# Residual rows prefetched during the expert stage, and the final weighted sum with its input and output transfers unrolled over all batches

A Trainium2 kernel in raw Bass, reviewed for correctness before it was run.

## The reference

~~~python
import numpy as np
import jax
import jax.numpy as jnp
def _softmax(x, axis=-1):
    return jax.nn.softmax(x, axis=axis)
def _gelu(x):
    return jax.nn.gelu(x, approximate=True)
def _silu(x):
    return jax.nn.silu(x)
def _sigmoid(x):
    return jax.nn.sigmoid(x)
def _layernorm(x, axis=-1, eps=1e-05):
    m = jnp.mean(x, axis=axis, keepdims=True)
    v = jnp.var(x, axis=axis, keepdims=True)
    return (x - m) / jnp.sqrt(v + eps)
def _scatter_add(tgt, idx, src, axis=0):
    return tgt.at[idx].add(src)
def _segment_sum(src, seg, n):
    return jax.ops.segment_sum(src, seg, n)
kernel_name = 'mk_xattn_ffn_d1_seqx_r4_7cbf67'
def setup_inputs(seed: int=0):
    np.random.seed(seed)
    _w = jnp.asarray
    def _rec_inputs():
        import jax
        import jax.numpy as jnp
        _rk = jax.random.key(seed)
        x = -0.0002928 + 1 * jax.random.normal(jax.random.fold_in(_rk, 1), (32, 256, 256), jnp.float32)
        _lenS = 256 - jax.random.randint(jax.random.fold_in(_rk, 7), (32,), 0, max(1, 256 // 4) + 1, jnp.int32)
        _lenS2 = 256 - jax.random.randint(jax.random.fold_in(_rk, 8), (32,), 0, max(1, 256 // 4) + 1, jnp.int32)
        _ctx_1024P = jax.random.normal(jax.random.fold_in(_rk, 11), (32, 16, 256), jnp.float32)
        _ctx_1024c = jax.random.dirichlet(jax.random.fold_in(_rk, 511), 0.3 * jnp.ones((16,), jnp.float32), (32, 256))
        _ctx_1024t = jnp.einsum('bsk,bkd->bsd', _ctx_1024c, _ctx_1024P)
        _ctx_1024t = _ctx_1024t * jax.lax.rsqrt(jnp.mean(jnp.square(_ctx_1024t)) + 1e-12) * 0.953939
        ctx_1024 = -1.39393e-06 + 0.999914 * (_ctx_1024t + 0.3 * jax.random.normal(jax.random.fold_in(_rk, 611), (32, 256, 256), jnp.float32))
        return (x, ctx_1024)
    x, ctx_1024 = _rec_inputs()
    def _L0_xattn_setup():
        import jax, jax.numpy as jnp
        import numpy as np
        B, N, QD, CD, H, DH = (2, 512, 256, 256, 8, 64)
        INNER = H * DH
        SCALE = DH ** (-0.5)
        def _split_heads(t):
            b, n, _ = t.shape
            return t.reshape(b, n, H, DH).transpose(0, 2, 1, 3)
        key = jax.random.key(seed)
        ks = jax.random.split(key, 11)
        s = lambda fan: 1.0 / np.sqrt(fan)
        return {'x': jax.random.normal(ks[0], (B, N, QD), jnp.float32), 'context': jax.random.normal(ks[1], (B, N, CD), jnp.float32), 'Wq1': jax.random.normal(ks[2], (QD, INNER), jnp.float32) * s(QD), 'Wk1': jax.random.normal(ks[3], (QD, INNER), jnp.float32) * s(QD), 'Wv1': jax.random.normal(ks[4], (QD, INNER), jnp.float32) * s(QD), 'Wq2': jax.random.normal(ks[5], (CD, INNER), jnp.float32) * s(CD), 'Wk2': jax.random.normal(ks[6], (CD, INNER), jnp.float32) * s(CD), 'Wv2': jax.random.normal(ks[7], (CD, INNER), jnp.float32) * s(CD), 'alpha_attn': jnp.zeros((), jnp.float32), 'Wout': jax.random.normal(ks[8], (INNER, QD), jnp.float32) * s(INNER), 'bout': jnp.zeros((QD,), jnp.float32)}
    _L0_xattn_all = _L0_xattn_setup()
    _L0_xattn_in = {k: v for k, v in _L0_xattn_all.items() if k in ('Wq1', 'Wk1', 'Wv1', 'Wq2', 'Wk2', 'Wv2', 'alpha_attn', 'Wout', 'bout')}
    del _L0_xattn_all
    def _L0_ffn_setup():
        import jax, jax.numpy as jnp
        import numpy as np
        N_EXPERTS = 16
        TOP_K = 4
        HIDDEN = 256
        INTER = 128
        B, S = (2, 256)
        key = jax.random.key(seed)
        k1, k2, k3, k4, k5 = jax.random.split(key, 5)
        return {'hidden_states': jax.random.normal(k1, (B, S, HIDDEN), dtype=jnp.float32), 'gate_w': jax.random.normal(k2, (N_EXPERTS, HIDDEN), dtype=jnp.float32) * 0.02, 'w1': jax.random.normal(k3, (N_EXPERTS, HIDDEN, INTER), dtype=jnp.float32) * 0.02, 'w3': jax.random.normal(k4, (N_EXPERTS, HIDDEN, INTER), dtype=jnp.float32) * 0.02, 'w2': jax.random.normal(k5, (N_EXPERTS, INTER, HIDDEN), dtype=jnp.float32) * 0.02}
    _L0_ffn_all = _L0_ffn_setup()
    _L0_ffn_in = {k: v for k, v in _L0_ffn_all.items() if k in ('gate_w', 'w1', 'w3', 'w2')}
    del _L0_ffn_all
    return {'x': x, 'ctx_1024': ctx_1024, 'L0_xattn_Wq1': _L0_xattn_in['Wq1'], 'L0_xattn_Wk1': _L0_xattn_in['Wk1'], 'L0_xattn_Wv1': _L0_xattn_in['Wv1'], 'L0_xattn_Wq2': _L0_xattn_in['Wq2'], 'L0_xattn_Wk2': _L0_xattn_in['Wk2'], 'L0_xattn_Wv2': _L0_xattn_in['Wv2'], 'L0_xattn_alpha_attn': _L0_xattn_in['alpha_attn'], 'L0_xattn_Wout': _L0_xattn_in['Wout'], 'L0_xattn_bout': _L0_xattn_in['bout'], 'L0_ffn_gate_w': _L0_ffn_in['gate_w'], 'L0_ffn_w1': _L0_ffn_in['w1'], 'L0_ffn_w3': _L0_ffn_in['w3'], 'L0_ffn_w2': _L0_ffn_in['w2']}
def reference(x, ctx_1024, L0_xattn_Wq1, L0_xattn_Wk1, L0_xattn_Wv1, L0_xattn_Wq2, L0_xattn_Wk2, L0_xattn_Wv2, L0_xattn_alpha_attn, L0_xattn_Wout, L0_xattn_bout, L0_ffn_gate_w, L0_ffn_w1, L0_ffn_w3, L0_ffn_w2):
    import jax
    import jax.numpy as jnp
    def _L0_xattn_ref(x, context, Wq1, Wk1, Wv1, Wq2, Wk2, Wv2, alpha_attn, Wout, bout):
        import jax, jax.numpy as jnp
        import numpy as np
        B, N, QD, CD, H, DH = (2, 512, 256, 256, 8, 64)
        INNER = H * DH
        SCALE = DH ** (-0.5)
        def _split_heads(t):
            b, n, _ = t.shape
            return t.reshape(b, n, H, DH).transpose(0, 2, 1, 3)
        q1 = _split_heads(x @ Wq1)
        k1 = _split_heads(x @ Wk1)
        v1 = _split_heads(x @ Wv1)
        q2 = _split_heads(context @ Wq2)
        k2 = _split_heads(context @ Wk2)
        v2 = _split_heads(context @ Wv2)
        sim1 = jnp.einsum('bhid,bhjd->bhij', q2, k1) * SCALE
        attn1 = jax.nn.softmax(sim1, axis=-1)
        out1 = jnp.einsum('bhij,bhjd->bhid', attn1, v1)
        sim2 = jnp.einsum('bhid,bhjd->bhij', q1, k2) * SCALE
        attn2 = jax.nn.softmax(sim2, axis=-1)
        out2 = jnp.einsum('bhij,bhjd->bhid', attn2, v2)
        alpha = jax.nn.sigmoid(alpha_attn)
        out = out1 * alpha + out2 * (1.0 - alpha)
        out = out.transpose(0, 2, 1, 3).reshape(out.shape[0], out.shape[2], INNER)
        return out @ Wout + bout
    def _L0_ffn_ref(hidden_states, gate_w, w1, w3, w2):
        import jax, jax.numpy as jnp
        import numpy as np
        N_EXPERTS = 16
        TOP_K = 4
        HIDDEN = 256
        INTER = 128
        B, S = (2, 256)
        b, s, h = hidden_states.shape
        x = hidden_states.reshape(-1, h)
        logits = jnp.einsum('th,eh->te', x, gate_w)
        probs = jax.nn.softmax(logits, axis=-1)
        topk_w, topk_idx = jax.lax.top_k(probs, TOP_K)
        topk_w = topk_w / jnp.sum(topk_w, axis=-1, keepdims=True)
        one_hot = (topk_idx[..., None] == jnp.arange(N_EXPERTS)).astype(topk_w.dtype)
        scores = jnp.einsum('tk,tke->te', topk_w, one_hot)
        g = jnp.einsum('th,ehi->tei', x, w1)
        u = jnp.einsum('th,ehi->tei', x, w3)
        act = jax.nn.silu(g) * u
        expert_out = jnp.einsum('tei,eih->teh', act, w2)
        out = jnp.einsum('teh,te->th', expert_out, scores)
        return out.reshape(b, s, h)
    x = x + _L0_xattn_ref(_layernorm(x, axis=-1), ctx_1024, L0_xattn_Wq1, L0_xattn_Wk1, L0_xattn_Wv1, L0_xattn_Wq2, L0_xattn_Wk2, L0_xattn_Wv2, L0_xattn_alpha_attn, L0_xattn_Wout, L0_xattn_bout)
    x = x + _L0_ffn_ref(_layernorm(x, axis=-1), L0_ffn_gate_w, L0_ffn_w1, L0_ffn_w3, L0_ffn_w2)
    return x
_drawn_inputs = setup_inputs
def setup_inputs(seed=0):
    import zlib
    import numpy as np
    out = dict(_drawn_inputs(seed))
    spreads = {'L0_xattn_bout': (0.0, 0.1)}
    factors = {'L0_ffn_gate_w': 8.0, 'L0_ffn_w1': 8.0, 'L0_ffn_w3': 8.0, 'L0_ffn_w2': 8.0}
    for name, (base, spread) in spreads.items():
        noise = np.random.default_rng([zlib.crc32(name.encode()), seed]).standard_normal(out[name].shape)
        drawn = base * np.exp(spread * noise) if base else spread * noise
        out[name] = jnp.asarray(drawn.astype(out[name].dtype))
    for name, factor in factors.items():
        out[name] = (out[name] * factor).astype(out[name].dtype)
    return out
~~~

## The kernel before

This version passed the check below.

Parts that the change does not touch are left out, as marked.

~~~python
import math
from contextlib import ExitStack
import concourse.bass as bass
from concourse import mybir
F32 = mybir.dt.float32
F32R = mybir.dt.float32r
U32 = mybir.dt.uint32
I32 = mybir.dt.int32
BF16 = mybir.dt.bfloat16
ALU = mybir.AluOpType
ACT = mybir.ActivationFunctionType
AX = mybir.AxisListType
P = 128
TOP_K = 4
EPS = 1e-5
HEAD_DIM = 64
def wait_alone(eng, sem, count):
    eng.wait_ge(sem, count)
    eng.nop(nofuse=True)
def flat(ap):
    names = " ".join("abcd"[:len(ap.shape) - 1])
    return ap.rearrange(f"p {names} -> p ({names})")
def spread(ap, axis, shape):
    return ap.unsqueeze(axis).to_broadcast(shape)
def wait(eng, sem, count):
    if isinstance(count, int) and count <= 0:
        return
    eng.wait_ge(sem, count)
def xattn_moe_kernel(nc, x, ctx, Wq1, Wk1, Wv1, Wq2, Wk2, Wv2, alpha_attn, Wout, bout,
                     gate_w, w1, w3, w2, out):
    B, S, D = x.shape
    INNER = Wq1.shape[1]
    E, _, I = w1.shape
    KT = D // P
    ST = S // P
    PAIRS = INNER // P
    STEPS = 2 * PAIRS
    PROJS = 6 * INNER * KT // 512
    LOWS = PROJS * 2 // 3
    SCALE = HEAD_DIM ** -0.5
    TOKENS = B * S
    TT = TOKENS // P
    GROUP = 2 * P
    REGION = TOKENS + GROUP
    ROW = D + 4
    GROUPS = TOKENS * TOP_K // GROUP + E
    MOST = TOKENS // GROUP
    DUMP = TOKENS * TOP_K
    PIECE = KT * INNER
    LOADS = 8
    TC = -(-GROUPS // P)
    assert S == 2 * P and D == 2 * P and INNER == 4 * P and I == P and B >= 4 and B % 4 == 0
    assert math.frexp(SCALE)[0] == 0.5
    assert GROUPS % LOADS == 0 and GROUPS >= 3 * LOADS
    ROUTER_STEPS = 20
    x_rows = nc.dram_tensor("x_rows", [E * REGION + E * GROUP, ROW], F32, kind="Internal").ap()
    y_rows = nc.dram_tensor("y_rows", [DUMP + 2 * E * GROUP, D], F32, kind="Internal").ap()
    mid_rows = nc.dram_tensor("mid_rows", [TOKENS, D], F32, kind="Internal").ap()
    group_table = nc.dram_tensor("group_table", [2, TC * P], I32, kind="Internal").ap()
    with ExitStack() as stack:
        def sb(name, shape, dt=F32, stack=stack):
            return stack.enter_context(nc.sbuf_tensor(name, shape, dt))
        def ps(name, shape, dt=F32, stack=stack):
            return stack.enter_context(nc.psum_tensor(name, shape, dt))
        def sem(name):
            return stack.enter_context(nc.semaphore(name))
        PROJ = [Wq2, Wk2, Wv2, Wk1, Wq1, Wv1]
        wgu_hi = sb("wgu_hi", [P, E, KT, 2, I], F32R)
        wdn_hi = sb("wdn_hi", [P, E, D], F32R)
        wgate = sb("wgate", [P, KT, 2, E], F32R)
        wout = sb("wout", [P, PAIRS, D])
        bias = sb("bias", [P, D])
        ident = sb("ident", [P, P])
        before = sb("before", [P, P], BF16)
        ones = sb("ones", [P, P], BF16)
        share = sb("share", [P, TT, TOP_K])
        al = sb("al", [P, 2])
        alphas = sb("alphas", [P, 2])
# ... lines 79 to 81 left out
        base = sb("base", [P, E])
        target = sb("target", [P, ST, TOP_K])
        table_row = sb("table_row", [1, 2, TC * P], I32)
        fills = sb("fills", [P, MOST])
        tri = sb("tri", [P, E, E])
        group_no = sb("group_no", [P, TC])
        with ExitStack() as a:
            qT = [[sb(f"qT{d}_{part}", [P, PAIRS, S], F32R, a) for part in ("hi", "lo")] for d in range(2)]
            kT = [[sb(f"kT{d}_{part}", [P, PAIRS, S], F32R, a) for part in ("hi", "lo")] for d in range(2)]
            wp = [sb("wp_hi", [P, 6, KT, INNER], F32R, a), sb("wp_lo", [P, 6, KT, INNER], F32R, a)]
            gate_rows = sb("gate_rows", [E, D], stack=a)
            val = [sb(f"val{d}", [P, ST, INNER], stack=a) for d in range(2)]
            rows = sb("rows", [P, ST, D], stack=a)
            rowsT = [[sb(f"rowsT{i}_{part}", [P, KT, S], F32R, a) for part in ("hi", "lo")] for i in range(2)]
            x_in = sb("x_in", [P, ST, D], stack=a)
            x_res = sb("x_res", [P, ST, D], stack=a)
            x_mid = sb("x_mid", [P, ST, D], stack=a)
            probs = [sb(f"probs{i}", [P, 2, ST, S], stack=a) for i in range(2)]
            probsT = sb("probsT", [P, 2, ST, S], stack=a)
            attnT = sb("attnT", [P, PAIRS, S], stack=a)
            moeT = [sb("moeT_hi", [P, KT, S], F32R, a), sb("moeT_lo", [P, KT, S], F32R, a)]
            routed = sb("routed", [P, ST, TOP_K, ROW], stack=a)
            middle_slots = [sb(f"middle_slot{i}", [P, PIECE], stack=a)[:, :] for i in range(2)]
            pad_target = sb("pad_target", [P, 2 * E, 2], I32, a)
            small = lambda name, shape, dt=F32: sb(name, shape, dt, a)
            nmx, sums, inv = ([small(f"{n}{i}", [P, 4]) for i in range(2)] for n in ("nmx", "sums", "inv"))
            stats = small("stats", [P, ST, 6])
            mv = small("mv", [P, ST, 2])
            ve = small("ve", [P, ST])
            rstd = small("rstd", [P, ST])
            lmax = small("lmax", [P, ST])
            lexp = small("lexp", [P, ST, E])
            lsum = small("lsum", [P, ST, E])
            pexp = small("pexp", [P, ST, E])
            top = small("top", [P, ST, 8])
            topi = small("topi", [P, ST, 8], U32)
            topf = small("topf", [P, ST, TOP_K])
            tsum = small("tsum", [P, ST])
            trec = small("trec", [P, ST])
            onehot = small("onehot", [P, ST, TOP_K, E])
            chosen = small("chosen", [P, ST, E])
            chosen_b = small("chosen_b", [P, ST, E], BF16)
            place = small("place", [P, ST, E])
            slotf = small("slotf", [P, ST, TOP_K])
            slot_i = small("slot_i", [P, ST, TOP_K], I32)
        with ExitStack() as later:
            late_slots = [sb(f"late_slot{i}", [P, PIECE], stack=later)[:, :] for i in range(E // 2 + E // 4)]
            wgu_lo = sb("wgu_lo", [P, E, KT, 2, I], F32R, later)
            wdn_lo = sb("wdn_lo", [P, E, D], F32R, later)
            wgu = [wgu_hi, wgu_lo]
            wdn = [wdn_hi, wdn_lo]
            xg = [sb(f"xg{i}", [P, 2, ROW], stack=later) for i in range(LOADS)]
            xgT = [[sb(f"xgT_hi{i}", [P, 2, KT, P], F32R, later), sb(f"xgT_lo{i}", [P, 2, KT, P], F32R, later)]
                   for i in range(2)]
            gated = [sb(f"gated{i}", [P, 2, I], stack=later) for i in range(2)]
            actT = [[sb(f"actT_hi{i}", [P, 2, P], F32R, later), sb(f"actT_lo{i}", [P, 2, P], F32R, later)]
                    for i in range(2)]
            y_out = [sb(f"y_out{i}", [P, 2, D], stack=later) for i in range(4)]
            plan = lambda name, shape, dt=F32: sb(name, shape, dt, later)
            count = plan("count", [P, E])
            over = plan("over", [P, E, MOST])
            ngroups = plan("ngroups", [P, E])
            trin = plan("trin", [P, E, E])
            ends = plan("ends", [P, E])
            past = plan("past", [P, TC, E])
            pastn = plan("pastn", [P, TC, E])
            texp = plan("texp", [P, TC])
            tstart = plan("tstart", [P, TC])
            trow = plan("trow", [P, TC])
            table = plan("table", [P, 2, TC], I32)
            base_i = plan("base_i", [P, E], I32)
        with ExitStack() as last:
            y_in = [sb(f"y_in{i}", [P, ST, TOP_K, D], stack=last) for i in range(4)]
            z = [sb(f"z{i}", [P, ST, D], stack=last) for i in range(4)]
        with ExitStack() as a:
            p_s = ps("p_s", [P, 4, 2 * S], stack=a)
            p_pt = ps("p_pt", [P, 2, 2 * S], stack=a)
            p_av = ps("p_av", [P, 2 * S], stack=a)
            p_x = ps("p_x", [P, 2 * S], stack=a)
        p_xt = ps("p_xt", [P, 2, 2, KT, P])
        p_gu = ps("p_gu", [P, 2, 2, 2 * I])
        p_at = ps("p_at", [P, 2, 512])
        p_y = ps("p_y", [P, 2, 2, D])
        sems = {}
        def new(*names):
            for n in names:
                sems[n] = sem(n)
            return [sems[n] for n in names] if len(names) > 1 else sems[names[0]]
        LATE_SLOTS = len(late_slots)
        early_in = [sem(f"early_in{i}") for i in range(4)]
        middle_in = [sem(f"middle_in{i}") for i in range(2)]
        late_in = [sem(f"late_in{i}") for i in range(LATE_SLOTS)]
        wout_in = new("wout_in")
        const_in, x_landed, ctx_landed, mid_stored, rows_sent, pads_sent = new(
            "const_in", "x_landed", "ctx_landed", "mid_stored", "rows_sent", "pads_sent")
        table_out, table_in = new("table_out", "table_in")
        xg_in = [sem(f"xg_in{i}") for i in range(LOADS)]
        y_sent = [sem(f"y_sent{i}") for i in range(4)]
        y_back = [sem(f"y_back{i}") for i in range(4)]
        out_stored = [sem(f"out_stored{i}") for i in range(4)]
        consts_set, al_set, early_hi, early_lo, middle_hi, late_lo, gate_t, gate_hi, gate_lo = new(
            "consts_set", "al_set", "early_hi", "early_lo", "middle_hi", "late_lo", "gate_t", "gate_hi", "gate_lo")
        ctx_t, x_t, rowsT_hi, rowsT_lo, proj_done, proj_out = new(
            "ctx_t", "x_t", "rowsT_hi_set", "rowsT_lo_set", "proj_done", "proj_out")
        proj_lo = new("proj_lo")
        scores_done, nmx_set, exp_done, inv_set, normed_p = new(
            "scores_done", "nmx_set", "exp_done", "inv_set", "normed_p")
        pt_done, pt_out_a, pt_out_b, av_done, attn_out, outp_done, mid_set = new(
            "pt_done", "pt_out_a", "pt_out_b", "av_done", "attn_out", "outp_done", "mid_set")
        stats_set, mv_set, ve_set, rstd_set, ln1_set, ln2_set, x_res_set = new(
            "stats_set", "mv_set", "ve_set", "rstd_set", "ln1_set", "ln2_set", "x_res_set")
        moe_t, moeT_hi, moeT_lo, logits_done, logits_read, router_step, router_exp, places_done, copies_set = new(
            "moe_t", "moeT_hi_set", "moeT_lo_set", "logits_done", "logits_read", "router_step", "router_exp",
            "places_done", "copies_set")
        plan_step = new("plan_step")
        xg_t, xgT_hi, xgT_lo, gu_done, tanh_done, gate_step, act_set, act_t, actT_hi, actT_lo, down_done, y_set = new(
            "xg_t", "xgT_hi_set", "xgT_lo_set", "gu_done", "tanh_done", "gate_step", "act_set", "act_t",
            "actT_hi_set", "actT_lo_set", "down_done", "y_set")
        z_step = new("z_step")
        x_dram = x.rearrange("b (t p) d -> b p t d", p=P)
        ctx_dram = ctx.rearrange("b (t p) d -> b p t d", p=P)
        out_dram = out.rearrange("b (t p) d -> b p t d", p=P)
        mid_dram = mid_rows.rearrange("(b t p) d -> b p t d", t=ST, p=P)
        y_dram = y_rows[0:DUMP, :].rearrange("(b t p k) d -> b p t k d", t=ST, p=P, k=TOP_K)
        early_slots = [flat(t) for t in (probs[0][:, :, :, :], probs[1][:, :, :, :], probsT[:, :, :, :], attnT[:, :, :])]
        def gate_up_source(e, slot):
# ... lines 208 to 212 left out
        EARLY = len(PROJ)
        QUERIES = (0, 4)
        LOAD_ORDER = (0, 1, 4, 3, 5, 2)
# ... lines 216 to 228 left out
        MIDDLE = len(middle)
        late = []
        for e in range(0, E, 2):
            v = late_slots[len(late)]
            late.append((v, gate_up_source(e, v), flat(wgu_hi[:, e:e + 2, :, :, :]), flat(wgu_lo[:, e:e + 2, :, :, :])))
        for e in range(0, E, 4):
            v = late_slots[len(late)]
            late.append((v, down_source(e, v), flat(wdn_hi[:, e:e + 4, :]), flat(wdn_lo[:, e:e + 4, :])))
        LATE = len(late)
# ... lines 238 to 243 left out
        N_CONST = 3
        EARLY_BEFORE = {0: (0, 1, 2), 3: (3,), 2: (4,), 8: (5,)}
        MIDDLE_BEFORE = {0: {9: 0, 10: 1, 1: 2, 4: 3}, 1: {3: 8, 8: 9, 9: 10, 1: 11}}
        MIDDLE_STEPS = {3: 4, 4: 5, 5: 6, 6: 7}
        assert EARLY == 6 and MIDDLE == 12 and STEPS == 8
        ORDER = (0, 3, 2, 8, 6, 9, 10, 11, 1, 7, 4, 5)
        LOW_ORDER = tuple(n for n in ORDER if n not in (4, 5, 10, 11))
# ... lines 251 to 256 left out
        def proj_bank(n):
            if n < 6:
                return p_s[:, (0, 2, 1, 3, 0, 1)[n], :]
            return (p_x[:, :], p_s[:, 3, :], p_s[:, 2, :], p_pt[:, 0, :], p_av[:, :], p_pt[:, 1, :])[n - 6]
        block = stack.enter_context(nc.Block())
        def stage_a(eng, body):
            body(-1, True, False, False, False)
            body(0, True, True, False, False)
            body(1, True, True, True, False)
            with eng.Fori(2, B - 1) as b:
                body(b, True, True, True, True)
            body(B - 1, False, True, True, True)
            body(B, False, False, True, True)
            body(B + 1, False, False, False, True)
        def stage_b(eng, body, before=0, after=3):
            for j in range(-before, LOADS):
                body(j, j % LOADS)
            with eng.Fori(1, GROUPS // LOADS - 1) as q:
                for r in range(LOADS):
                    body(LOADS * q + r, r)
            for j in range(GROUPS - LOADS, GROUPS + after):
                body(j, j % LOADS)
        def exists(j):
            return not isinstance(j, int) or 0 <= j < GROUPS
        def pad(eng, row, n, groups):
            to = x_rows[bass.ds(row, groups * GROUP), :].rearrange("(n p) d -> p n d", p=P)
            eng.dma_start(to[:, :, 0:D], spread(bias[:, :], 1, [P, 2 * groups, D])).then_inc(pads_sent, 16)
            eng.dma_start(to[:, :, D:D + 1].bitcast(I32), flat(pad_target[:, n:n + groups, :]).unsqueeze(2),
# ... lines 285 to 290 left out
        def _(sp):
# ... lines 292 to 307 left out
            def iteration(b, load, store):
# ... lines 309 to 311 left out
                if store:
                    sp.wait_ge(mid_set, b)
                    sp.dma_start(mid_dram[b - 1], x_mid[:, :, :]).then_inc(mid_stored, 16)
                if load:
                    sp.wait_ge(ln1_set, b + 1)
# ... lines 317 to 324 left out
            pad(sp, E * REGION, E, E)
            with sp.Fori(1, B - 1) as b:
                iteration(b, True, True)
            iteration(B - 1, False, True)
            sp.wait_ge(outp_done, B)
            for n in range(LATE):
                load_piece(late, n, late_in)
            iteration(B, False, True)
            sp.wait_ge(plan_step, 15)
            sp.dma_start(group_table.rearrange("v (c p) -> p v c", p=P), table[:, :, :],
                         allow_slow_non_contiguous=True).then_inc(table_out, 16)
            pad_experts(sp, range(0, E, 2))
            sp.wait_ge(table_out, 16)
            sp.dma_start(table_row[:, :, :], group_table.rearrange("(a v) n -> a v n", a=1)).then_inc(table_in, 16)
            sp.wait_ge(rows_sent, 16 * ST * TOP_K * B)
            sp.wait_ge(pads_sent, 32 * (E + 1))
            sp.wait_ge(table_in, 16)
            def load_group(j, r):
                row = sp.value_load(table_row[0:1, 0, bass.ds(j, 1)], min_val=0, max_val=E * REGION + (E - 1) * GROUP)
                sp.dma_start(xg[r][:, :, 0:D + 1],
                             x_rows[bass.ds(row, GROUP), 0:D + 1].rearrange("(n p) d -> p n d", p=P)).then_inc(xg_in[r], 16)
            for r in range(LOADS):
                load_group(r, r)
            with sp.Fori(1, GROUPS // LOADS) as q:
                for r in range(LOADS):
                    wait_alone(sp, xg_t, LOADS * (q - 1) + r + 1)
                    sp.wait_ge(y_sent[r % 4], 32 * (2 * q + r // 4 - 1))
                    load_group(LOADS * q + r, r)
            for i in range(4):
                sp.wait_ge(y_sent[i], 32 * (GROUPS // 4))
            sp.wait_ge(mid_stored, 16 * B)
            for r in range(4):
                sp.dma_start(y_in[r][:, :, :, :], y_dram[r]).then_inc(y_back[r], 16)
                sp.dma_start(z[r][:, :, :], mid_dram[r]).then_inc(y_back[r], 16)
            if B > 4:
                with sp.Fori(1, B // 4) as q:
                    for r in range(4):
                        sp.wait_ge(out_stored[r], 16 * q)
                        sp.dma_start(y_in[r][:, :, :, :], y_dram[4 * q + r]).then_inc(y_back[r], 16)
                        sp.dma_start(z[r][:, :, :], mid_dram[4 * q + r]).then_inc(y_back[r], 16)
        @block.gpsimd
        def _(pool):
            for t in (ident, before, ones, routed):
                v = t[tuple([slice(None)] * len(t.shape))]
                pool.memset(v, 1.0 if t is ones or t is before else 0.0).then_inc(consts_set, 1)
            pool.wait_ge(consts_set, 4)
            pool.affine_select(out=ident[:, :], in_=ident[:, :], compare_op=ALU.not_equal, fill=1.0,
                               base=0, pattern=[[-1, P]], channel_multiplier=1).then_inc(consts_set, 1)
            pool.affine_select(out=before[:, :], in_=before[:, :], compare_op=ALU.is_gt, fill=0.0,
                               base=0, pattern=[[1, P]], channel_multiplier=-1).then_inc(consts_set, 1)
            pool.iota(pad_target[:, :, :], [[GROUP, 2 * E], [P, 2]], base=DUMP, channel_multiplier=1).then_inc(consts_set, 1)
            pool.memset(mhalf[:, :], -0.5).then_inc(consts_set, 1)
            for t, pattern, start, mult in (
                    (expert[:, :], [[1, E]], 0, 0),
                    (region[:, :], [[REGION, E]], 0, 0),
                    (base[:, :], [[REGION, E]], 0, 0),
                    (target[:, :, :], [[P * TOP_K, ST], [1, TOP_K]], 0, TOP_K),
                    (fills[:, :], [[GROUP, MOST]], 0, 0),
                    (tri[:, :, :], [[1, E], [-1, E]], 0, 0),
                    (group_no[:, :], [[P, TC]], 0, 1)):
                pool.iota(t, pattern, base=start, channel_multiplier=mult,
                          allow_small_or_imprecise_dtypes=True).then_inc(consts_set, 1)
            pool.wait_ge(const_in, 16 * N_CONST)
# ... lines 388 to 390 left out
            def send(i):
                t, k = i // TOP_K, i % TOP_K
                pool.indirect_dma_start(x_rows, bass.IndirectOffsetOnAxis(ap=slot_i[:, t, k:k + 1], axis=0),
                                        routed[:, t, k, :], None).then_inc(rows_sent, 16)
            def normalise(b, u):
# ... lines 396 to 401 left out
            def iteration(b, nxt, cur, prev, old):
# ... lines 403 to 406 left out
                if old:
                    wait_alone(pool, router_step, ROUTER_STEPS * (b - 1))
                    wait_alone(pool, copies_set, b - 1)
                    for i in range(ST * TOP_K):
                        send(i)
                if cur:
# ... lines 413 to 423 left out
            def return_group(j, r):
                if exists(j):
                    wait_alone(pool, y_set, j + 1)
                    for i in range(2):
                        pool.indirect_dma_start(
                            y_rows, bass.IndirectOffsetOnAxis(ap=xg[r][:, i, D:D + 1].bitcast(I32), axis=0),
                            y_out[r % 4][:, i, :], None).then_inc(y_sent[r % 4], 16)
            stage_b(pool, return_group, after=0)
        @block.scalar
        def _(act):
# ... lines 434 to 545 left out
            def copies(m, t):
                act.wait_ge(ln2_set, m + 1)
                ins = act.copy(routed[:, t, 1:TOP_K, 0:D], spread(routed[:, t, 0, 0:D], 1, [P, TOP_K - 1, D]))
                if t == ST - 1:
                    ins.then_inc(copies_set, 1)
            stage_a(act, iteration)
            act.wait_ge(plan_step, 15)
            pad_experts(act, range(1, E, 2))
            def group(j, r):
                if exists(j - 1):
                    i = (r + 1) % 2
                    act.wait_ge(gu_done, j)
                    wait(act, act_t, j - 2)
                    act.activation(gated[i][:, :, :], p_gu[:, i, :, 0:I], ACT.Tanh, scale=0.5).then_inc(tanh_done, 1)
                if exists(j - 2):
                    i = r % 2
                    act.wait_ge(act_t, j - 1)
                    wait(act, down_done, j - 3)
                    act.copy(flat(actT[i][0][:, :, :]), p_at[:, i, 0:2 * P]).then_inc(actT_hi, 1)
                if exists(j - 3):
                    i, o = (r + 1) % 2, (r + 1) % 4
                    act.wait_ge(down_done, j - 2)
                    wait(act, y_sent[o], 8 * (j - 3 - o))
                    act.copy(flat(y_out[o][:, :, :]), flat(p_y[:, i, :, :])).then_inc(y_set, 1)
                if exists(j + 1):
                    i = (r + 1) % 2
                    act.wait_ge(xg_t, j + 2)
                    wait(act, gu_done, j)
                    act.copy(flat(xgT[i][0][:, :, :, :]), flat(p_xt[:, i, :, :, :])).then_inc(xgT_hi, 1)
            stage_b(act, group, before=1, after=3)
            for r in range(4):
                act.wait_ge(z_step, ST * TOP_K * (r + 1))
                act.dma_start(out_dram[r], z[r][:, :, :]).then_inc(out_stored[r], 16)
            if B > 4:
                with act.Fori(1, B // 4) as q:
                    for r in range(4):
                        act.wait_ge(z_step, ST * TOP_K * (4 * q + r + 1))
                        act.dma_start(out_dram[4 * q + r], z[r][:, :, :]).then_inc(out_stored[r], 16)
            for r in range(4):
                act.wait_ge(out_stored[r], 16 * (B // 4))
        @block.vector
        def _(dve):
            dve.wait_ge(al_set, 1)
            dve.tensor_scalar(alphas[:, 0:1], al[:, 1:2], 0.5, 0.5, ALU.mult, ALU.add).then_inc(al_set, 1)
            dve.tensor_scalar(alphas[:, 1:2], al[:, 1:2], -0.5, 0.5, ALU.mult, ALU.add).then_inc(al_set, 1)
            dve.wait_ge(gate_hi, 1)
            dve.tensor_tensor(wgate[:, :, 1, :], p_x[:, 0:KT * E].rearrange("p (k e) -> p k e", k=KT),
                              wgate[:, :, 0, :].bitcast(F32), ALU.subtract).then_inc(gate_lo, 1)
            dve.wait_ge(consts_set, 15)
            def probsT_out(b, u):
                dve.wait_ge(pt_done, 2 * (STEPS * b + u) + 2)
                wait(dve, av_done, STEPS * b + u)
                dve.tensor_copy(flat(probsT[:, 1, :, :]), p_pt[:, 1, :]).then_inc(pt_out_b, 1)
            def norm_stats(n, src):
                for t in range(ST):
                    last = dve.bn_stats(stats[:, t, :], src[:, t, :])
                last.then_inc(stats_set, 1)
                wait_alone(dve, stats_set, n)
                for t in range(ST):
                    last = dve.bn_aggr(mv[:, t, :], stats[:, t, :])
                last.then_inc(mv_set, 1)
                dve.wait_ge(mv_set, n)
                dve.tensor_scalar(ve[:, :], mv[:, :, 1], EPS, None, ALU.add).then_inc(ve_set, 1)
            def norm_apply(n, src, dst, done):
                dve.wait_ge(rstd_set, n)
                for t in range(ST):
                    last = dve.tensor_scalar(dst(t), src[:, t, :], mv[:, t, 0:1], rstd[:, t:t + 1],
                                             ALU.subtract, ALU.mult)
                last.then_inc(done, 1)
            def read_logits(m):
                step = ROUTER_STEPS * m
# ... lines 617 to 619 left out
                dve.wait_ge(router_step, step + 1)
                dve.tensor_reduce(lmax[:, :], lsum[:, :, :], AX.X, ALU.max).then_inc(router_step, 1)
                dve.wait_ge(router_step, step + 2)
                dve.tensor_tensor(lexp[:, :, :], lsum[:, :, :], spread(lmax[:, :], 2, [P, ST, E]),
                                  ALU.subtract).then_inc(logits_read, 1)
            def router_top(m):
                step = ROUTER_STEPS * m
                wait_alone(dve, router_exp, m + 1)
                for t in range(ST):
                    dve.max(top[:, t, :], pexp[:, t, :]).then_inc(router_step, 1)
                dve.wait_ge(router_step, step + 4)
                dve.tensor_reduce(tsum[:, :], top[:, :, 0:TOP_K], AX.X, ALU.add).then_inc(router_step, 1)
                for t in range(ST):
                    dve.max_index(topi[:, t, :], top[:, t, :], pexp[:, t, :]).then_inc(router_step, 1)
            def router_onehot(m):
                step = ROUTER_STEPS * m
                TE = [P, ST, TOP_K, E]
                dve.wait_ge(router_step, step + 7)
                dve.tensor_copy(topf[:, :, :], topi[:, :, 0:TOP_K]).then_inc(router_step, 1)
                dve.reciprocal(trec[:, :], tsum[:, :]).then_inc(router_step, 1)
                dve.wait_ge(router_step, step + 9)
                dve.tensor_tensor(onehot[:, :, :, :], spread(spread(expert[:, :], 1, [P, TOP_K, E]), 1, TE),
                                  spread(topf[:, :, :], 3, TE), ALU.is_equal).then_inc(router_step, 1)
                dve.scalar_tensor_tensor(share[:, bass.ds(ST * m, ST), :], top[:, :, 0:TOP_K], 0.5,
                                         spread(trec[:, :], 2, [P, ST, TOP_K]),
                                         ALU.mult, ALU.mult).then_inc(router_step, 1)
            def router_chosen(m):
# ... lines 647 to 652 left out
            def route(m):
                step = ROUTER_STEPS * m
                TE = [P, ST, TOP_K, E]
# ... lines 656 to 667 left out
                dve.wait_ge(router_step, step + 19)
                dve.tensor_scalar(target[:, :, :], target[:, :, :], float(S * TOP_K), None,
                                  ALU.add).then_inc(router_step, 1)
            def row_max(b, u):
# ... lines 672 to 674 left out
                dve.tensor_reduce(nmx[i][:, :], p_s[:, 2 * i:2 * i + 2, :].rearrange("p h (t k) -> p (h t) k", t=ST),
                                  AX.X, ALU.max, negate=True).then_inc(nmx_set, 1)
            def normalise(b, u):
                i = u % 2
# ... lines 679 to 696 left out
            def iteration(b, nxt, cur, prev, old):
# ... lines 698 to 728 left out
                if prev:
                    dve.wait_ge(outp_done, pb + 1)
                    dve.wait_ge(x_res_set, pb + 1)
                    wait(dve, mid_stored, 16 * pb)
                    dve.tensor_tensor(flat(x_mid[:, :, :]), p_x[:, :], flat(x_res[:, :, :]),
                                      ALU.add).then_inc(mid_set, 1)
# ... lines 735 to 741 left out
                if prev:
                    wait(dve, rows_sent, 16 * ST * TOP_K * pb)
                    norm_apply(norm2(b, cur), x_mid, lambda t: routed[:, t, 0, 0:D], ln2_set)
                if cur:
# ... lines 746 to 777 left out
            TE = [P, TC, E]
# ... lines 779 to 795 left out
            planned(dve.tensor_copy(table[:, 0, :], trow[:, :]))
            for n in range(LATE):
                dve.wait_ge(late_in[n], arrived(late, LATE_SLOTS, n))
                slot, _, hi, lo = late[n]
                dve.tensor_tensor(lo, slot, hi.bitcast(F32), ALU.subtract).then_inc(late_lo, 1)
            def group(j, r):
                if exists(j - 1):
                    i = (r + 1) % 2
                    dve.wait_ge(tanh_done, j)
                    dve.scalar_tensor_tensor(gated[i][:, :, :], gated[i][:, :, :], 1.0, p_gu[:, i, :, 0:I],
                                             ALU.add, ALU.mult).then_inc(gate_step, 1)
                    dve.wait_ge(gate_step, j)
                    dve.tensor_tensor(gated[i][:, :, :], p_gu[:, i, :, I:2 * I], gated[i][:, :, :],
                                      ALU.mult).then_inc(act_set, 1)
                if exists(j - 2):
                    i = r % 2
                    dve.wait_ge(actT_hi, j - 1)
                    wait(dve, down_done, j - 3)
                    dve.tensor_tensor(flat(actT[i][1][:, :, :]), p_at[:, i, 0:2 * P],
                                      flat(actT[i][0][:, :, :]).bitcast(F32), ALU.subtract).then_inc(actT_lo, 1)
                if exists(j + 1):
                    i = (r + 1) % 2
                    dve.wait_ge(xgT_hi, j + 2)
                    wait(dve, gu_done, j)
                    dve.tensor_tensor(flat(xgT[i][1][:, :, :, :]), flat(p_xt[:, i, :, :, :]),
                                      flat(xgT[i][0][:, :, :, :]).bitcast(F32), ALU.subtract).then_inc(xgT_lo, 1)
            stage_b(dve, group, before=1, after=2)
            def total(b, r, loads):
                dve.wait_ge(y_back[r], loads)
                for k in range(TOP_K):
                    for t in range(ST):
                        if k:
                            dve.wait_ge(z_step, ST * TOP_K * b + ST * k + t - 1)
                        dve.scalar_tensor_tensor(z[r][:, t, :], y_in[r][:, t, k, :],
                                                 share[:, bass.ds(ST * b + t, 1), k], z[r][:, t, :],
                                                 ALU.mult, ALU.add).then_inc(z_step, 1)
            for r in range(4):
                total(r, r, 32)
            if B > 4:
                with dve.Fori(1, B // 4) as q:
                    for r in range(4):
                        total(4 * q + r, r, 32 * (q + 1))
        @block.tensor
        def _(pe):
            pe.wait_ge(consts_set, 15)
            pe.wait_ge(const_in, 16 * N_CONST)
            for k in range(KT):
                last = pe.transpose(p_x[:, k * E:(k + 1) * E], gate_rows[:, k * P:(k + 1) * P], ident[0:E, 0:E])
            last.then_inc(gate_t, 1)
            PASSES = ((0, 0), (0, 1), (1, 0))
            def transpose_rows(dst, src):
                for k in range(KT):
                    for t in range(ST):
                        mm = pe.transpose(dst[:, k * S + t * P:k * S + (t + 1) * P],
                                          src(t)[:, k * P:(k + 1) * P], ident[:, :])
                return mm
            def project_cols(n, w, pair0):
                for j in range(2):
                    c = (pair0 + j) * P
                    i = 0
                    for k in range(KT):
                        for a, r in PASSES:
                            mm = pe.matmul(proj_bank(n)[:, j * S:(j + 1) * S], wp[a][:, w, k, c:c + P],
                                           rowsT[w // 3][r][:, k, :], start=(i == 0), stop=(i == 5))
                            i += 1
# ... lines 861 to 1063 left out
            pe.wait_ge(middle_hi, MIDDLE)
            pe.wait_ge(late_lo, LATE)
            def expert_of(j):
                return pe.value_load(table_row[0:1, 1, bass.ds(j, 1)], min_val=0, max_val=E - 1)
            experts = {}
            def group(j, r):
                if exists(j - 2) and r < 2:
                    experts[(r - 2) % LOADS] = expert_of(j - 2)
                if exists(j + 1):
                    i = (r + 1) % 2
                    pe.wait_ge(xg_in[(r + 1) % LOADS], xg_loads(j + 1, r + 1))
                    wait(pe, xgT_lo, j)
                    for n in range(2):
                        for k in range(KT):
                            mm = pe.transpose(p_xt[:, i, n, k, :], xg[(r + 1) % LOADS][:, n, k * P:(k + 1) * P], ident[:, :])
                    mm.then_inc(xg_t, 1)
                if exists(j):
                    i = r % 2
# ... lines 1082 to 1084 left out
                    for n in range(2):
                        m = 0
                        for k in range(KT):
                            for h, a in PASSES:
                                mm = pe.matmul(p_gu[:, i, n, :], xgT[i][h][:, n, k, :],
                                               wgu[a][:, bass.ds(experts[r], 1), k, :, :].rearrange("p e g i -> p (e g i)"),
                                               start=(m == 0), stop=(m == 5))
                                m += 1
# ... lines 1093 to 1100 left out
                if exists(j - 2):
# ... lines 1102 to 1104 left out
                    for n in range(2):
                        for m, (h, a) in enumerate(PASSES):
                            mm = pe.matmul(p_y[:, i, n, :], actT[i][h][:, n, :],
                                           wdn[a][:, bass.ds(experts[(r - 2) % LOADS], 1), :].rearrange("p e d -> p (e d)"),
                                           start=(m == 0), stop=(m == 2))
                    mm.then_inc(down_done, 1)
            def xg_loads(j, r):
                return 16 // LOADS * (j - r % LOADS) + 16
            stage_b(pe, group, before=1, after=2)
_INS = ['x', 'ctx_1024', 'L0_xattn_Wq1', 'L0_xattn_Wk1', 'L0_xattn_Wv1', 'L0_xattn_Wq2', 'L0_xattn_Wk2',
        'L0_xattn_Wv2', 'L0_xattn_alpha_attn', 'L0_xattn_Wout', 'L0_xattn_bout', 'L0_ffn_gate_w', 'L0_ffn_w1',
        'L0_ffn_w3', 'L0_ffn_w2']
def kernel(**inputs):
    import numpy as _np
    import concourse.bacc as _bacc
    from concourse import mybir as _mybir
    from concourse.bass_utils import run_bass_kernel_spmd as _run
    nc = _bacc.Bacc("TRN2", target_bir_lowering=False, num_devices=1)
    arrays, args = {}, []
    for name in _INS:
        a = _np.ascontiguousarray(inputs[name])
        arrays[f"in_{name}_dram"] = a
        args.append(nc.dram_tensor(f"in_{name}_dram", a.shape, _mybir.dt.from_np(a.dtype), kind="ExternalInput").ap())
    shape = _np.shape(inputs["x"])
    args.append(nc.dram_tensor("out_0_dram", shape, _mybir.dt.float32, kind="ExternalOutput").ap())
# ... lines 1130 to 1133 left out
~~~

## The change

The last phase adds four weighted expert rows to each token's residual. Before, it loaded both through four rotating buffers and waited for each output store before reusing one. This version gives every batch its own residual tile `z[b]`. The first 24 tiles are loaded while the expert groups run, in the space the low-part weight staging slots no longer need; the last eight go over `wdn_lo` once the experts finish. The final loops become static, and a `y_in` buffer is refilled as soon as its sum is done, with no wait on the output store.

~~~diff
--- before.py
+++ after.py
@@ -47,8 +47,9 @@
     MOST = TOKENS // GROUP
     DUMP = TOKENS * TOP_K
     PIECE = KT * INNER
     LOADS = 8
+    Z_AHEAD = 24
     TC = -(-GROUPS // P)
     assert S == 2 * P and D == 2 * P and INNER == 4 * P and I == P and B >= 4 and B % 4 == 0
     assert math.frexp(SCALE)[0] == 0.5
     assert GROUPS % LOADS == 0 and GROUPS >= 3 * LOADS
@@ -124,9 +125,11 @@
             place = small("place", [P, ST, E])
             slotf = small("slotf", [P, ST, TOP_K])
             slot_i = small("slot_i", [P, ST, TOP_K], I32)
         with ExitStack() as later:
-            late_slots = [sb(f"late_slot{i}", [P, PIECE], stack=later)[:, :] for i in range(E // 2 + E // 4)]
+            with ExitStack() as loading:
+                late_slots = [sb(f"late_slot{i}", [P, PIECE], stack=loading)[:, :] for i in range(E // 2 + E // 4)]
+            z_ahead = [sb(f"z_ahead{i}", [P, ST, D], stack=later) for i in range(Z_AHEAD)]
             wgu_lo = sb("wgu_lo", [P, E, KT, 2, I], F32R, later)
             wdn_lo = sb("wdn_lo", [P, E, D], F32R, later)
             wgu = [wgu_hi, wgu_lo]
             wdn = [wdn_hi, wdn_lo]
@@ -150,10 +153,11 @@
             trow = plan("trow", [P, TC])
             table = plan("table", [P, 2, TC], I32)
             base_i = plan("base_i", [P, E], I32)
         with ExitStack() as last:
+            sb("z_held", [P, Z_AHEAD * ST * D], stack=last)
             y_in = [sb(f"y_in{i}", [P, ST, TOP_K, D], stack=last) for i in range(4)]
-            z = [sb(f"z{i}", [P, ST, D], stack=last) for i in range(4)]
+            z = z_ahead + [sb(f"z{b}", [P, ST, D], stack=last) for b in range(Z_AHEAD, B)]
         with ExitStack() as a:
             p_s = ps("p_s", [P, 4, 2 * S], stack=a)
             p_pt = ps("p_pt", [P, 2, 2 * S], stack=a)
             p_av = ps("p_av", [P, 2 * S], stack=a)
@@ -177,9 +181,10 @@
         table_out, table_in = new("table_out", "table_in")
         xg_in = [sem(f"xg_in{i}") for i in range(LOADS)]
         y_sent = [sem(f"y_sent{i}") for i in range(4)]
         y_back = [sem(f"y_back{i}") for i in range(4)]
-        out_stored = [sem(f"out_stored{i}") for i in range(4)]
+        z_back = sem("z_back")
+        out_stored = sem("out_stored")
         consts_set, al_set, early_hi, early_lo, middle_hi, late_lo, gate_t, gate_hi, gate_lo = new(
             "consts_set", "al_set", "early_hi", "early_lo", "middle_hi", "late_lo", "gate_t", "gate_hi", "gate_lo")
         ctx_t, x_t, rowsT_hi, rowsT_lo, proj_done, proj_out = new(
             "ctx_t", "x_t", "rowsT_hi_set", "rowsT_lo_set", "proj_done", "proj_out")
@@ -344,25 +349,31 @@
                 sp.dma_start(xg[r][:, :, 0:D + 1],
                              x_rows[bass.ds(row, GROUP), 0:D + 1].rearrange("(n p) d -> p n d", p=P)).then_inc(xg_in[r], 16)
             for r in range(LOADS):
                 load_group(r, r)
-            with sp.Fori(1, GROUPS // LOADS) as q:
+            def next_group(q, r):
+                wait_alone(sp, xg_t, LOADS * (q - 1) + r + 1)
+                sp.wait_ge(y_sent[r % 4], 32 * (2 * q + r // 4 - 1))
+                load_group(LOADS * q + r, r)
+            def load_z(b):
+                sp.dma_start(z[b][:, :, :], mid_dram[b]).then_inc(z_back, 16)
+            sp.wait_ge(mid_stored, 16 * B)
+            sp.wait_ge(late_lo, LATE)
+            for q in range(1, Z_AHEAD // LOADS + 1):
                 for r in range(LOADS):
-                    wait_alone(sp, xg_t, LOADS * (q - 1) + r + 1)
-                    sp.wait_ge(y_sent[r % 4], 32 * (2 * q + r // 4 - 1))
-                    load_group(LOADS * q + r, r)
+                    next_group(q, r)
+                    load_z(LOADS * (q - 1) + r)
+            with sp.Fori(Z_AHEAD // LOADS + 1, GROUPS // LOADS) as q:
+                for r in range(LOADS):
+                    next_group(q, r)
             for i in range(4):
                 sp.wait_ge(y_sent[i], 32 * (GROUPS // 4))
-            sp.wait_ge(mid_stored, 16 * B)
-            for r in range(4):
-                sp.dma_start(y_in[r][:, :, :, :], y_dram[r]).then_inc(y_back[r], 16)
-                sp.dma_start(z[r][:, :, :], mid_dram[r]).then_inc(y_back[r], 16)
-            if B > 4:
-                with sp.Fori(1, B // 4) as q:
-                    for r in range(4):
-                        sp.wait_ge(out_stored[r], 16 * q)
-                        sp.dma_start(y_in[r][:, :, :, :], y_dram[4 * q + r]).then_inc(y_back[r], 16)
-                        sp.dma_start(z[r][:, :, :], mid_dram[4 * q + r]).then_inc(y_back[r], 16)
+            for b in range(B):
+                if b >= 4:
+                    sp.wait_ge(z_step, ST * TOP_K * (b - 3))
+                sp.dma_start(y_in[b % 4][:, :, :, :], y_dram[b]).then_inc(y_back[b % 4], 16)
+                if b >= Z_AHEAD:
+                    load_z(b)
         @block.gpsimd
         def _(pool):
             for t in (ident, before, ones, routed):
                 v = t[tuple([slice(None)] * len(t.shape))]
@@ -572,18 +583,12 @@
                     act.wait_ge(xg_t, j + 2)
                     wait(act, gu_done, j)
                     act.copy(flat(xgT[i][0][:, :, :, :]), flat(p_xt[:, i, :, :, :])).then_inc(xgT_hi, 1)
             stage_b(act, group, before=1, after=3)
-            for r in range(4):
-                act.wait_ge(z_step, ST * TOP_K * (r + 1))
-                act.dma_start(out_dram[r], z[r][:, :, :]).then_inc(out_stored[r], 16)
-            if B > 4:
-                with act.Fori(1, B // 4) as q:
-                    for r in range(4):
-                        act.wait_ge(z_step, ST * TOP_K * (4 * q + r + 1))
-                        act.dma_start(out_dram[4 * q + r], z[r][:, :, :]).then_inc(out_stored[r], 16)
-            for r in range(4):
-                act.wait_ge(out_stored[r], 16 * (B // 4))
+            for b in range(B):
+                act.wait_ge(z_step, ST * TOP_K * (b + 1))
+                act.dma_start(out_dram[b], z[b][:, :, :]).then_inc(out_stored, 16)
+            act.wait_ge(out_stored, 16 * B)
         @block.vector
         def _(dve):
             dve.wait_ge(al_set, 1)
             dve.tensor_scalar(alphas[:, 0:1], al[:, 1:2], 0.5, 0.5, ALU.mult, ALU.add).then_inc(al_set, 1)
@@ -819,23 +824,18 @@
                     wait(dve, gu_done, j)
                     dve.tensor_tensor(flat(xgT[i][1][:, :, :, :]), flat(p_xt[:, i, :, :, :]),
                                       flat(xgT[i][0][:, :, :, :]).bitcast(F32), ALU.subtract).then_inc(xgT_lo, 1)
             stage_b(dve, group, before=1, after=2)
-            def total(b, r, loads):
-                dve.wait_ge(y_back[r], loads)
+            for b in range(B):
+                dve.wait_ge(y_back[b % 4], 16 * (b // 4 + 1))
+                dve.wait_ge(z_back, 16 * max(b + 1, Z_AHEAD))
                 for k in range(TOP_K):
                     for t in range(ST):
                         if k:
                             dve.wait_ge(z_step, ST * TOP_K * b + ST * k + t - 1)
-                        dve.scalar_tensor_tensor(z[r][:, t, :], y_in[r][:, t, k, :],
-                                                 share[:, bass.ds(ST * b + t, 1), k], z[r][:, t, :],
+                        dve.scalar_tensor_tensor(z[b][:, t, :], y_in[b % 4][:, t, k, :],
+                                                 share[:, ST * b + t, k:k + 1], z[b][:, t, :],
                                                  ALU.mult, ALU.add).then_inc(z_step, 1)
-            for r in range(4):
-                total(r, r, 32)
-            if B > 4:
-                with dve.Fori(1, B // 4) as q:
-                    for r in range(4):
-                        total(4 * q + r, r, 32 * (q + 1))
         @block.tensor
         def _(pe):
             pe.wait_ge(consts_set, 15)
             pe.wait_ge(const_in, 16 * N_CONST)
~~~

## The check

The check is the build for the chip, then a run in the instruction-level simulator with its race detector on. The run must end, and the outputs must be finite and agree with the reference within bounds. The ways it can end:

A. it passes
B. a data race: two accesses to the same memory (SBUF, PSUM or DRAM) that nothing orders, a PSUM bank conflict among them
C. a semaphore race: a wait that different increments can meet, or an increment or clear that is not ordered with a wait and can change what the wait sees
D. deadlock or hang: instructions wait on each other for ever, whether the build finds the cycle, the simulator stops, or the run times out
E. NaN or inf turns up in an output or on the way
F. wrong values: finite, but they differ from the reference by more than the check allows
G. a read of memory that was never written or still holds another tile's data, or an access out of bounds
H. the build refuses the kernel: no space, an operand or instruction that the hardware rules do not allow, or a check of the builder such as low-precision accumulation
I. the chip stops the program with an error

## The review, before the run

Sizes: B=32, TOKENS=8192, GROUPS=144, LOADS=8, E=16, ST=2, TOP_K=4, D=256.

**SBUF overlay.** There are 12 `late_slots` of 4 KiB per partition, 48 KiB in all. The 24 `z_ahead` tiles of 2 KiB are also 48 KiB, so they cover the slots exactly and `wgu_lo` keeps its address. `z_held` reserves the same 48 KiB in `last`. The four `y_in` tiles (32 KiB) then lie on `wgu_lo`, and `z[24..31]` (16 KiB) on `wdn_lo`. Space is no worse than before.

**z_ahead against late slots.** In the code shown, DVE is the reader of the late slots, in `dve.tensor_tensor(lo, slot, ...)`, which increments `late_lo`. SP waits `sp.wait_ge(late_lo, LATE)` before the first `load_z`. All 12 late loads were issued earlier, so this wait cannot deadlock. Safe.

**mid_rows.** `sp.wait_ge(mid_stored, 16 * B)` now precedes every read of it. Safe.

**y_in and z[24..31] against wgu_lo and wdn_lo.** SP waits for each `y_sent[i]` to reach 32·36. That follows `y_set`, then `down_done`, for the last group. PE runs in order, so all gate/up and down matmuls are finished. Safe.

**Group loads.** Static q=1..3 plus `Fori(4, 18)` cover the old 1..17. `load_z` takes indices 0..23 once each. The `y_sent` thresholds are unchanged. Safe.

**y_in reuse.** Load b waits `z_step` ≥ 8(b−3), which means the sum for b−4 is complete. `y_back[b % 4]` has one load outstanding per semaphore, so 16(b//4+1) is exact. Safe.

**z_step and out_stored.** DVE's inner wait 8b+2k+t−1 is exactly the end of step (k−1, t). ACT stores after 8(b+1). `out_stored` is waited on only at its full total of 512. `share[:, ST * b + t, k:k+1]` is still a [P,1] scalar operand. Safe.

**z_back.** This place deserves the least trust. One semaphore serves all 32 residual loads. DVE waits:

`dve.wait_ge(z_back, 16 * max(b + 1, Z_AHEAD))`

For b<24 the threshold is 384, the total of the first 24 loads. Load 24 is issued only after `z_step` ≥ 168, that is after DVE has passed that wait. So 384 has one meaning.

From b=24 the threshold counts single loads: 400, 416, and so on. SP issues load 24 after `z_step` ≥ 168, load 25 after 176, load 26 after 184 and load 27 after 192. DVE reaches the wait for 400 once it has issued the sum for b=23, when `z_step` is at most 192. Loads 24 to 27 can therefore all be in flight at that wait.

Nothing orders load 25's increment after the wait for 400. Increments from 25, 26 or 27 can meet it while `z[24]` has not landed.

Issuing all of them from SP does not help. The Trainium skill's page "DMA: Bandwidth & Descriptors" says completion is not FIFO per issuing engine, and that two transfers in flight on one semaphore can fill each other's count. It asks for one semaphore per in-flight slot.

The `y_back` wait does not close the gap, since it proves only that `y_in` for b=24 arrived. The other ring transfers shown follow the per-slot rule: `xg_in`, `y_sent`, `y_back`. `z_back` breaks it for the last eight batches. The wait at 512 is a full total; 400 to 496 are ambiguous.

The same gap leaves DVE's read of `z[24]` unordered against its DMA, so a data race report is the second possibility. If the detector counted one queue's transfers as completing in order, the kernel would pass. Values would probably be right in a simulated run.

**Numerics.** Order of accumulation is unchanged and all tiles are written before being read, apart from the gap above.

Chances: A 0.16, B 0.10, C 0.67, D 0.02, E 0.01, F 0.01, G 0.01, H 0.02, I 0.00.

Forecast: C.

## The result

The version failed with a semaphore race.

~~~text
SemaphoreRace: DVE (I-4439) waits for semaphore $143 z_back >= 400, which can be met by SP (I-1130) (incremented it to 400) and also by SP (I-1139) (incremented it to 448): on hardware the wait may pass after either.
~~~

## The repair

A later version passed the same check. Against the failing version:

~~~diff
--- before.py
+++ after.py
@@ -348,37 +348,37 @@
                 row = sp.value_load(table_row[0:1, 0, bass.ds(j, 1)], min_val=0, max_val=E * REGION + (E - 1) * GROUP)
                 sp.dma_start(xg[r][:, :, 0:D + 1],
                              x_rows[bass.ds(row, GROUP), 0:D + 1].rearrange("(n p) d -> p n d", p=P)).then_inc(xg_in[r], 16)
             for r in range(LOADS):
                 load_group(r, r)
             def next_group(q, r):
                 wait_alone(sp, xg_t, LOADS * (q - 1) + r + 1)
                 sp.wait_ge(y_sent[r % 4], 32 * (2 * q + r // 4 - 1))
                 load_group(LOADS * q + r, r)
-            def load_z(b):
-                sp.dma_start(z[b][:, :, :], mid_dram[b]).then_inc(z_back, 16)
+            def load_z(b, landed):
+                sp.dma_start(z[b][:, :, :], mid_dram[b]).then_inc(landed, 16)
             sp.wait_ge(mid_stored, 16 * B)
             sp.wait_ge(late_lo, LATE)
             for q in range(1, Z_AHEAD // LOADS + 1):
                 for r in range(LOADS):
                     next_group(q, r)
-                    load_z(LOADS * (q - 1) + r)
+                    load_z(LOADS * (q - 1) + r, z_back)
             with sp.Fori(Z_AHEAD // LOADS + 1, GROUPS // LOADS) as q:
                 for r in range(LOADS):
                     next_group(q, r)
             for i in range(4):
                 sp.wait_ge(y_sent[i], 32 * (GROUPS // 4))
             for b in range(B):
                 if b >= 4:
                     sp.wait_ge(z_step, ST * TOP_K * (b - 3))
                 sp.dma_start(y_in[b % 4][:, :, :, :], y_dram[b]).then_inc(y_back[b % 4], 16)
                 if b >= Z_AHEAD:
-                    load_z(b)
+                    load_z(b, y_back[b % 4])
         @block.gpsimd
         def _(pool):
             for t in (ident, before, ones, routed):
                 v = t[tuple([slice(None)] * len(t.shape))]
                 pool.memset(v, 1.0 if t is ones or t is before else 0.0).then_inc(consts_set, 1)
             pool.wait_ge(consts_set, 4)
             pool.affine_select(out=ident[:, :], in_=ident[:, :], compare_op=ALU.not_equal, fill=1.0,
                                base=0, pattern=[[-1, P]], channel_multiplier=1).then_inc(consts_set, 1)
             pool.affine_select(out=before[:, :], in_=before[:, :], compare_op=ALU.is_gt, fill=0.0,
@@ -820,20 +820,21 @@
                                       flat(actT[i][0][:, :, :]).bitcast(F32), ALU.subtract).then_inc(actT_lo, 1)
                 if exists(j + 1):
                     i = (r + 1) % 2
                     dve.wait_ge(xgT_hi, j + 2)
                     wait(dve, gu_done, j)
                     dve.tensor_tensor(flat(xgT[i][1][:, :, :, :]), flat(p_xt[:, i, :, :, :]),
                                       flat(xgT[i][0][:, :, :, :]).bitcast(F32), ALU.subtract).then_inc(xgT_lo, 1)
             stage_b(dve, group, before=1, after=2)
             for b in range(B):
-                dve.wait_ge(y_back[b % 4], 16 * (b // 4 + 1))
-                dve.wait_ge(z_back, 16 * max(b + 1, Z_AHEAD))
+                dve.wait_ge(y_back[b % 4], 16 * (b // 4 + 1 + max(0, (b - Z_AHEAD) // 4 + 1)))
+                if b == 0:
+                    dve.wait_ge(z_back, 16 * Z_AHEAD)
                 for k in range(TOP_K):
                     for t in range(ST):
                         if k:
                             dve.wait_ge(z_step, ST * TOP_K * b + ST * k + t - 1)
                         dve.scalar_tensor_tensor(z[b][:, t, :], y_in[b % 4][:, t, k, :],
                                                  share[:, ST * b + t, k:k + 1], z[b][:, t, :],
                                                  ALU.mult, ALU.add).then_inc(z_step, 1)
         @block.tensor
         def _(pe):
~~~

## Which parts matter

Each of these was run through the same check:

- only the part of the repair at lines 829 to 830 (from `dve.wait_ge(y_back[b % 4], 16 * (b // 4 + 1))`) of the failing version: deadlocked ("DeadlockException: Deadlock detected! / simulate(): machine quiescent with 17 timeline(s) still parked — deadlock: /   core 0 I-1141: parked on SemWait { wait: SyncWait { sync_type: semaphore, id: 202, ant_name: Some("z_step"), wait_mode: sem_ge_imm, wait_value: Some(200), wait_reg: None }, receive_overhead_ns: 0 }")
- the repair without its part at lines 829 to 830 (from `dve.wait_ge(y_back[b % 4], 16 * (b // 4 + 1))`) of the failing version: failed with a semaphore race ("SemaphoreRace: DVE (I-4438) waits for semaphore $139 y_back0 >= 112, which can be met by SP (I-1129) (incremented it to 112) and also by SP (I-1130) (incremented it to 128): on hardware the wait may pass after either.")

## Why

**The fault.** All 32 residual loads count on one semaphore, through `sp.dma_start(z[b][:, :, :], mid_dram[b]).then_inc(z_back, 16)`. The reader then counts single loads on it:

`dve.wait_ge(z_back, 16 * max(b + 1, Z_AHEAD))`

For b up to 23 the threshold is 16·24 = 384. At b=0 no more than 24 loads can have been issued, so 384 is a full total there, and the waits at b=1 to 23 are then already met. At b=24 the threshold is 400, and there the count stops being a total.

**The arithmetic of the message.** SP may start batch b of its last loop when `sp.wait_ge(z_step, ST * TOP_K * (b - 3))` is met. With 8 steps per batch, that is 168 for b=24, 176 for 25, 184 for 26 and 192 for 27. Before DVE passes the b=24 wait it has issued the sums of batches 0 to 23, which bring `z_step` to 192.

So `load_z(24)`, `load_z(25)`, `load_z(26)` and `load_z(27)` can all be issued before that wait passes. `load_z(28)` cannot, because it needs `z_step` at 200.

The 25th increment, from b=24, takes `z_back` to 16·25 = 400. The 28th, from b=27, takes it to 16·28 = 448. These are the two values in the message: I-1130 "incremented it to 400" and I-1139 "incremented it to 448". Nothing orders the second after the wait, so `z_back >= 400` does not prove that `z[24]` has landed.

**The repair.** It has two halves that need each other.
- SP moves the last eight loads to `load_z(b, y_back[b % 4])`, so `z_back` carries only the first 24.
- DVE counts both loads of a batch, with `16 * (b // 4 + 1 + max(0, (b - Z_AHEAD) // 4 + 1))`, and waits on `z_back` once, at 384.

At b=24 the `y_back[0]` threshold is 16·(7 + 1) = 128. Seven `y_in` loads and one `z` load have been issued on that semaphore. The next increment on it is the `y_in` load of b=28, which needs `z_step` at 200, past this wait. At b=28 the threshold is 16·(8 + 2) = 160, again everything issued. Every threshold is a full total, so this cures the ambiguity and does not merely silence the check.

**What the part runs decide.**
- Only the DVE lines changed: deadlock. In code order, DVE stands at b=24, before its sum, waiting for `y_back[0]` at 128. SP has issued the `y_in` load of b=24 (112) and put `z[24]` on `z_back`. SP stands later, at b=28, in front of the next `y_in` load for that buffer. The parked wait on `z_step` for 200 is that trip, since 8·(28 − 3) = 200. DVE needs the load behind SP's wait, and SP needs the sum behind DVE's wait.
- Only the SP lines changed: the race moves to `y_back0 >= 112`. The `y_in` load of b=24 brings it to 112 and the `z[24]` load to 128. The old threshold counts one of two transfers in flight.

**What has nothing to do with it.** The `landed` parameter is plumbing, and passing `z_back` for the first 24 loads keeps their behaviour. The waits dropped for b=1 to 23 repeated the threshold 384. The overlay of `z_ahead`, the earlier `mid_stored` and `late_lo` waits, the static loops and `out_stored` are unchanged in the passing version.

**Not settled.** Why the tool names the increment to 448 rather than 416 or 432 is not shown; 448 is the last that can come before the wait passes. Whether any run read a wrong `z[24]` is not shown either. One semaphore per late residual tile should also work, but was not run.

## On a chip

It could do harm on a chip: increments from later `z` loads could let DVE read and rewrite `z[24]` before its own load had fully landed, giving wrong output rows. This rests on the Trainium skill, "DMA: Bandwidth & Descriptors", which reports stale reads measured on trn2 when two DMAs in flight shared a semaphore. How often it would strike this kernel, where SP issues up to three batches ahead, is not run.

## The review in hindsight

The review was right in letter and in place. The deciding step was to ask which loads can be in flight at each threshold: "Loads 24 to 27 can therefore all be in flight at that wait." It got there by setting SP's issue condition, 8(b−3), against the 192 that DVE's earlier sums allow, and the tool's 400 and 448 are the first and last of those four loads.

It also separated the harmless part of the same wait from the faulty part: "So 384 has one meaning." The repair agrees, since it keeps the wait for 384 and passes.

It closed the likely escape too, by noting that the `y_back` wait "proves only that `y_in` for b=24 arrived". The part run that failed at `y_back0 >= 112` shows that once the two loads of a batch share `y_back`, the threshold must count both. No real flaw shows against the evidence.

## What to carry to other kernels

When several DMAs count on one semaphore, list for each wait every transfer that may have been issued before the wait passes. Unless an earlier wait already proved that count, to the waiting engine or to whoever issues the transfers left out, the threshold must be the total of all of them, not the count up to the one that is needed. Issuing them from one engine does not order their completions. When a transfer moves to another semaphore, change the waits in the same step: here one half alone deadlocked and the other half alone raced on the new semaphore.
